# A change to a kernel

A Trainium2 kernel in raw Bass. Each change is traced through the code before it is run; then its result is given, and at the end why.

## The inputs

From the reference program:

~~~python
kernel_name = 'mk_cond_seq_d2_seqx_r8_b1f871'
~~~

The reference program's inputs, by name, type and shape:

~~~text
x: float32 [2, 512, 128]
cond_1024: float32 [2, 128]
L0_cond_norm1_w: float32 [128]
L0_cond_film1_w: float32 [128, 256]
L0_cond_film1_b: float32 [256]
L0_cond_q_w: float32 [128, 128]
L0_cond_q_b: float32 [128]
L0_cond_k_w: float32 [128, 128]
L0_cond_k_b: float32 [128]
L0_cond_v_w: float32 [128, 128]
L0_cond_v_b: float32 [128]
L0_cond_proj_w: float32 [128, 128]
L0_cond_proj_b: float32 [128]
L0_cond_norm2_w: float32 [128]
L0_cond_film2_w: float32 [128, 256]
L0_cond_film2_b: float32 [256]
L0_cond_mlp_w1: float32 [128, 512]
L0_cond_mlp_b1: float32 [512]
L0_cond_mlp_w2: float32 [512, 128]
L0_cond_mlp_b2: float32 [128]
L1_cond_W_ada: float32 [128, 128]
L1_cond_b_ada: float32 [128]
L1_cond_ln1_g: float32 [128]
L1_cond_ln1_b: float32 [128]
L1_cond_Wqkv: float32 [3072, 128]
L1_cond_qn_g: float32 [64]
L1_cond_qn_b: float32 [64]
L1_cond_kn_g: float32 [64]
L1_cond_kn_b: float32 [64]
L1_cond_Wout: float32 [128, 1024]
L1_cond_mlp_g: float32 [128]
L1_cond_mlp_b: float32 [128]
L1_cond_Wgate: float32 [8, 128]
L1_cond_fc1s: float32 [8, 512, 128]
L1_cond_b1s: float32 [8, 512]
L1_cond_fc2s: float32 [8, 128, 512]
L1_cond_b2s: float32 [8, 128]
~~~

## The kernel

This version passes the check below. Parts that the changes do not touch are left out, as marked.

~~~python
from contextlib import ExitStack
import concourse.bass as bass
from concourse import mybir
P = 128
F32 = mybir.dt.float32
F32R = mybir.dt.float32r
BF16 = mybir.dt.bfloat16
I32 = mybir.dt.int32
ALU = mybir.AluOpType
ACT = mybir.ActivationFunctionType
AX = mybir.AxisListType.X
BYTES = {F32: 4, F32R: 4, BF16: 2, I32: 4}
# ... lines 13 to 19 left out
def wait(eng, semaphore, value):
    if isinstance(value, int) and value <= 0:
# ... lines 22 to 25 left out
def film_attention_then_expert_choice(
# ... lines 27 to 30 left out
    B, N, D = x.shape
    TOK = B * N
    TC = TOK // P
    NC = N // P
# ... lines 35 to 41 left out
    CAP = TOK // E
    DC = DD // P
    UNITS = H * B
    PER = 4
    STEPS = UNITS // PER
# ... lines 47 to 49 left out
    CANDS = (1 << DIGIT) - 1
    DIGITS = BITS // DIGIT
    NOWHERE = 255.0
    assert D == P and CAP == P and B == 2 and NC == 4 and HD == 64 and HC == DC == 4 and E == 8
    ctx = ExitStack()
    with ctx:
        class Area:
            def __init__(self, start):
                self.at = start
            def __call__(self, name, shape, dt=F32):
                size = BYTES[dt]
                for n in shape[1:]:
                    size *= n
                t = nc.alloc_sbuf_tensor_at(name, shape, dt, offset=self.at)
                self.at += (size + 31) // 32 * 32
                return t
        def sem(name):
# ... lines 67 to 73 stand in the diff
        ident = keep("ident", [P, P])
        ones_bf = keep("ones_bf", [P, P], BF16)
        before_bf = keep("before_bf", [P, P], BF16)
        iota_row = keep("iota_row", [P, P])
        minus_half = keep("minus_half", [P, TC])
        centring = keep("centring", [P, P])
        minus_ident = keep("minus_ident", [P, P], F32R)
        shift = keep("shift", [P, TC])
        early_rows = keep("early_rows", [EARLY, P])
        late_rows = keep("late_rows", [NROWS - EARLY, P])
        cols = keep("cols", [P, NROWS])
        affine = keep("affine", [P, 3, 2, B])
        silu = keep("silu", [P, 3, B])
        x_att = keep("x_att", [P, TC, D])
        wout_T = keep("wout_T", [P, KC, D])
        wgate_T = keep("wgate_T", [P, E])
        table_call = keep("table_call", [P, 2])
# ... lines 91 to 97 left out
        h_T = early("h_T", [P, TOK])
        h_hi = early("h_hi", [P, TOK], F32R)
        h_lo = early("h_lo", [P, TOK], F32R)
        fc_start = early.at
        sq0 = early("sq0", [P, TC, D])
        xn = early("xn", [P, TC, D])
        mlp_start = early.at
        qT0 = early("qT0", [P, TOK])
        kT0 = early("kT0", [P, TOK])
        v0 = early("v0", [P, TC, D])
        oT0 = early("oT0", [P, TOK])
        u0 = Area(mlp_start)("u0", [P, HC, TOK])
        x_mid = early("x_mid", [P, TC, D])
        p0 = early("p0", [P, 2, N])
# ... lines 112 to 146 left out
        v_s = loop("v_s", [P, PER, NC, D])
        kq32 = loop("kq32", [P, 2, N // 2])
        q_s = loop("q_s", [P, 2, 2, N], F32R)
        k_s = loop("k_s", [P, 2, 2, N], F32R)
        k_low = loop("k_low", [P, 2, 2, N], F32R)
        negmax = loop("negmax", [P, 4])
        probs = loop("probs", [P, 2, N])
# ... lines 154 to 159 left out
        onehot_T = moe("onehot_T", [P, E, TOK], F32R)
# ... lines 161 to 163 left out
        xa_T = moe2("xa_T", [P, TOK])
# ... lines 165 to 169 left out
        sum_T = Area(area_start + 16 * E * D)("sum_T", [P, TOK])
# ... lines 171 to 190 left out
        w_rows = Area(area_start + 20 * E * D)("w_rows", [E, 2, N])
# ... lines 192 to 201 left out
        norm_in, norm_sq, norm_ss, norm_rstd, norm_done, norm_T, h_act, h_dve, h_split = (
            sem(n) for n in ("norm_in", "norm_sq", "norm_ss", "norm_rstd", "norm_done", "norm_T",
                             "h_act", "h_dve", "h_split"))
# ... lines 205 to 213 left out
        qkv_done, sq_done, ss_done, rstd_done, normed, v_taken, v_placed = (
            sem(n) for n in ("qkv_done", "sq_done", "ss_done", "rstd_done", "normed", "v_taken", "v_placed"))
        kqT_done, kq_affine, highs_done, lows_done, q_hi_moved, split_done, o_normed = (
            sem(n) for n in ("kqT_done", "kq_affine", "highs_done", "lows_done", "q_hi_moved", "split_done",
# ... lines 218 to 220 left out
        scores_done, max_done, exp_done, probsT_done, probs_copied, pv_done = (
            sem(n) for n in ("scores_done", "max_done", "exp_done", "probsT_done", "probs_copied", "pv_done"))
        xaT_done, xaT_act, xaT_dve, logits_done, logits_sub, gate_exp, gate_ready = (
            sem(n) for n in ("xaT_done", "xaT_act", "xaT_dve", "logits_done", "logits_sub", "gate_exp",
                             "gate_ready"))
        tn_means, tn_ss, tn_scale, tn_done, tn_high, tn_diff, tn_split = (
            sem(n) for n in ("tn_means", "tn_ss", "tn_scale", "tn_done", "tn_high", "tn_diff", "tn_split"))
        digit_step, cmp_done, count_done = sem("digit_step"), sem("cmp_done"), sem("count_done")
        masks_ready, ranks_done, taken_ready, slots_done, slots_ready, hots_done, gate_split = (
            sem(n) for n in ("masks_ready", "ranks_done", "taken_ready", "slots_done", "slots_ready",
                             "hots_done", "gate_split"))
        fcT_done, fcT_copied = sem("fcT_done"), sem("fcT_copied")
        xg_done, xg_ready, wslot_done, wslot_ready, hotT_done, hotT_copied = (
            sem(n) for n in ("xg_done", "xg_ready", "wslot_done", "wslot_ready", "hotT_done",
                             "hotT_copied"))
        w_rows_done, w_rows_copied = sem("w_rows_done"), sem("w_rows_copied")
        sum_copied, sumT_done = sem("sum_copied"), sem("sumT_done")
# ... lines 238 to 246 stand in the diff
        def kq_from(p):
# ... lines 248 to 262 stand in the diff
                return () if p is None else ((p, p),)
            return ((u + ahead, j + ahead),) if c == chunk else ()
        def attended(b):
            return UNITS - (B - 1 - b) * PER // B
        QK_BANKS, WOUT_BANKS, V_BANKS = 2 * KC // 4, KC // 4, H // 4
        W_BANKS = QK_BANKS + WOUT_BANKS + V_BANKS
        SPLITS = QK_BANKS + V_BANKS
        def weight_bank(n):
            return bank[7] if n < QK_BANKS + WOUT_BANKS else bank[5 + n % 2]
        def weight_part(t, n):
            if n < QK_BANKS:
                kind, h0 = (1, 0)[n * 4 // KC], n * 8 % H
                return t[:, h0:h0 + 8, kind * HD:kind * HD + HD]
            m = n - QK_BANKS - WOUT_BANKS
            h0 = m // 2 * 8
            return t[:, h0:h0 + 8, 2 * HD:2 * HD + D].rearrange("p (k t) d -> p t k d", t=2)[:, m % 2, :, :]
        def weight_psum(n):
# ... lines 280 to 292 left out
        for name, halves in (("kq_g", (kn_g, qn_g)), ("kq_b", (kn_b, qn_b))):
            r = late_at(name)
            for half, v in enumerate(halves):
                late_loads.append((late_rows[r:r + 1, half * HD:half * HD + HD], v.rearrange("(a d) -> a d", a=1)))
        block = ctx.enter_context(nc.Block())
        @block.sync
        def _(sp):
            for dst, src in early_loads:
                sp.dma_start(dst, src).then_inc(early_in, 16)
            sp.dma_start(film1[:, :], film1_w).then_inc(film1_in, 16)
            for t, src in ((wq0, q_w), (wk0, k_w), (wv0, v_w)):
                sp.dma_start(t[:, :], src).then_inc(qkv_in, 16)
            for t, src in ((vb0, v_b), (pb0, proj_b), (mb0, mlp_b2)):
                sp.dma_start(t[:, :], src.rearrange("(a d) -> a d", a=1).to_broadcast([P, D]))\
                  .then_inc(bcast_in, 16)
            sp.dma_start(wada[:, :], W_ada).then_inc(wada_in, 16)
            for dst, src in late_loads:
                sp.dma_start(dst, src).then_inc(late_in, 16)
            sp.dma_start(film2[:, :], film2_w).then_inc(film2_in, 16)
            sp.dma_start(wp0[:, :], proj_w).then_inc(proj_in, 16)
            sp.dma_start(w10[:, :], mlp_w1).then_inc(mlp_in, 16)
            sp.dma_start(w20[:, :, :], mlp_w2.rearrange("(c p) d -> p c d", p=P)).then_inc(mlp_in, 16)
# ... lines 315 to 321 stand in the diff
            sp.dma_start(b2_all[:, :, :], b2s.unsqueeze(0).to_broadcast([P, E, D])).then_inc(fc_in, 16)
            for half in range(2):
                sp.wait_ge(final_ready, half + 1)
                sp.dma_start(out[half].rearrange("(c p) d -> p c d", p=P),
                             final[:, half * NC:half * NC + NC, :]).then_inc(stored, 16)
            sp.wait_ge(stored, 32)
        @block.gpsimd
        def _(pool):
            steps = [0]
            def link(ins):
                steps[0] += 1
                ins.then_inc(pool_step, 1)
                pool.wait_ge(pool_step, steps[0])
            link(pool.memset(ident[:, :], 0.0))
            pool.affine_select(out=ident[:, :], in_=ident[:, :], compare_op=ALU.not_equal, fill=1.0, base=0,
                               pattern=[[-1, P]], channel_multiplier=1).then_inc(consts, 1)
            pool.memset(minus_half[:, :], -0.5).then_inc(consts, 1)
# ... lines 339 to 361 left out
            bias = lambda t: t[:, :].unsqueeze(1).to_broadcast([P, TC, D])
            pool.tensor_tensor(x_in[:, :, :], x_in[:, :, :], bias(pb0), ALU.add).then_inc(xpb_ready, 1)
# ... lines 364 to 371 left out
            def piece_scale(p, lows_before):
                wait(pool, ss_done, p + 1)
                wait(pool, normed, p)
                wait(pool, lows_done, 2 * lows_before)
                pool.tensor_tensor(qk_rstd[:, :, :].rearrange("p c t -> p (c t)"),
                                   qk_ms[:, :, :].rearrange("p c t -> p (c t)"),
                                   minus_half[:, 0:2 * NC], ALU.pow).then_inc(rstd_done, 1)
            def piece_low(p, p_in, scales_before):
                wait(pool, highs_done, p + 1)
                wait(pool, rstd_done, scales_before)
                wait(pool, scores_done, group_unused(p, p_in))
                for lo, dst in ((HD, q_s), (0, k_low)):
                    hi = lo + HD
                    pool.tensor_tensor(piece_at(dst, p_in, lo, hi), kq32[lo:hi, :, :],
                                       piece_at(k_s, p_in, lo, hi).bitcast(F32), ALU.subtract)\
                        .then_inc(lows_done, 1)
            def body(i, last=False):
                for j in range(PER):
                    u = i * PER + j
                    if not (last and j >= PER - 3):
                        piece_scale(u + 3, u + 2)
                    if not (last and j >= PER - 2):
                        piece_low(u + 2, j + 2, UNITS if last else u + 4)
            piece_scale(0, 0)
            piece_scale(1, 0)
            at = slice(NC, TC)
            pool.wait_ge(centre_ready, 1)
            pool.tensor_tensor(xn[:, at, :], x_att[:, at, :], spread(centre[:, at], [P, NC, D]), ALU.add)\
# ... lines 400 to 411 stand in the diff
            pool.wait_ge(tn_ss, TC)
            link(pool.tensor_scalar(meansq[:, :], sumsq[:, :], 1.0 / D, EPS1, ALU.mult, ALU.add))
            link(pool.tensor_tensor(rstd[:, :], meansq[:, :], minus_half[:, :], ALU.pow))
            pool.tensor_tensor(shift[:, :], centre[:, :], rstd[:, :], ALU.mult).then_inc(tn_scale, 1)
        @block.scalar
        def _(act):
            act.dma_start(x_in[:, :, :], x.rearrange("b (c p) d -> p (b c) d", p=P)).then_inc(x_loaded, 16)
            act.dma_start(wqkv_raw[:, :, :], Wqkv.rearrange("(c p) d -> p c d", p=P)).then_inc(wqkv_in, 16)
            act.wait_ge(x_loaded, 16)
            def square(src, b):
                act.activation(sq0[:, b * NC:b * NC + NC, :], src[:, b * NC:b * NC + NC, :], ACT.Square)\
                   .then_inc(norm_sq, 1)
            square(x_in, 0)
            square(x_in, 1)
            act.wait_ge(cols_ready, 1)
            act.activation(silu[:, 0, :], cols[:, 0:B], ACT.Exp, scale=-1.0).then_inc(cond_exp, 1)
            def into_h(k):
                act.wait_ge(norm_T, 2 * k + 1)
                if k < 2:
                    act.wait_ge(affine_ready, k + 1)
                act.activation(h_T[:, 0:N], bank[1][:, :], ACT.Identity, bias=affine[:, k, 1, 0:1],
                               scale=affine[:, k, 0, 0:1]).then_inc(h_act, 1)
            into_h(0)
            for b in range(B):
                act.wait_ge(qkv0_done, 3 * b + 2)
                act.activation(kT0[:, b * N:b * N + N], bank[5 + b][:, :], ACT.Identity, bias=col("k_b"))\
# ... lines 438 to 451 left out
            for g in range(TC):
                act.wait_ge(max0_done, g + 1)
                wait(act, pT0_done, g - 1)
                act.activation(p0[:, g % 2, :], bank[1 + g % 2][:, :], ACT.Exp, bias=soft0[:, g, 0:1],
# ... lines 456 to 471 left out
            def gelu0(n):
                b, c = n // HC, n % HC
                act.wait_ge(u0_done, n + 1)
                act.activation(u0[:, c, b * N:b * N + N], bank[3 + n % 2][:, :], ACT.Gelu,
                               bias=col("mlp_b1", c)).then_inc(gelu0_done, 1)
# ... lines 477 to 483 left out
            square(xn, 0)
            for n in range(HC, 2 * HC):
                gelu0(n)
            act.wait_ge(norm_T, 5)
            for half in range(2):
                act.activation(h_T[:, half * (N // 2):(half + 1) * (N // 2)],
                               bank[1][:, half * (N // 2):(half + 1) * (N // 2)], ACT.Identity,
                               bias=affine[:, 2, 1, 0:1], scale=affine[:, 2, 0, 0:1]).then_inc(h_act, 1)
            act.activation(table_call[:, 0:1], minus_half[:, 0:1], ACT.Exp)
            def piece_in(p, p_in):
                wait(act, qkv_done, p + 1)
                wait(act, sq_summed, p)
                qkv = in_banks(p)
                act.activation(qk_sq[:, :, :, :].rearrange("p c t d -> p c (t d)"), qkv[:, :, 0:2 * HD],
                               ACT.Square).then_inc(sq_done, 1)
                wait(act, v_placed, p - 1)
                act.activation(v_new[:, p_in % 2, :, :], qkv[:, :, 2 * HD:2 * HD + D], ACT.Copy)\
                   .then_inc(v_taken, 1)
# ... lines 502 to 508 left out
            def piece_affine(p):
                wait(act, kqT_done, p + 1)
                if not (isinstance(p, int) and p == 1):
                    wait(act, lows_done, 2 * p)
                act.activation(kq_from(p).rearrange("p h n -> p (h n)"), bank[5][:, :], ACT.Identity,
                               bias=col("kq_b"), scale=col("kq_g")).then_inc(kq_affine, 1)
# ... lines 515 to 523 left out
            def chunk_exp(g, u, c, j):
# ... lines 525 to 528 left out
                act.activation(probs[:, c % 2, :], bank[c % 2][:, :], ACT.Exp, bias=negmax[:, c:c + 1],
                               accum_out=row_sum[:, j % 2, c:c + 1]).then_inc(exp_done, 1)
            def copy_probs(g, c):
                wait(act, probsT_done, g + 1)
                wait(act, pv_done, g - 1)
                act.activation(probs_T[:, c % 2, :, :].rearrange("p c n -> p (c n)"), bank[2 + c % 2][:, :],
                               ACT.Copy).then_inc(probs_copied, 1)
            def body(i, first=False, last=False):
                for j in range(PER):
                    u = i * PER + j
                    start = first and j == 0
                    for c in range(NC):
                        g = u * NC + c
                        if not (last and j >= PER - 3):
                            for p, p_in in due("enter", first, u, j, c, 0, 3):
                                piece_in(p, p_in)
                        if not (last and j >= PER - 2):
                            for p, _ in due("affine", first, u, j, c, 1, 2):
                                piece_affine(p)
# ... lines 548 to 557 stand in the diff
            piece_in(0, 0)
            piece_in(1, 1)
            piece_place(0, 0)
            piece_place(1, 1)
            piece_affine(0)
            q_high(0)
            piece_affine(1)
            act.wait_ge(norm_in, 2)
# ... lines 566 to 572 stand in the diff
            body(STEPS - 1, last=True)
            copy_probs(UNITS * NC - 2, 0)
            copy_probs(UNITS * NC - 1, 1)
            for b in range(B):
                act.wait_ge(o_normed, attended(b))
                for t in range(b * NC, b * NC + NC):
                    act.activation(tn_sq[:, t, :], x_att[:, t, :], ACT.Identity, scale=-1.0 / D,
                                   accum_out=centre[:, t:t + 1]).then_inc(tn_means, 1)
                if b == 0:
                    act.wait_ge(xaT_done, 1)
                    act.activation(xa_T[:, 0:N], bank[6], ACT.Copy).then_inc(xaT_act, 1)
            act.wait_ge(logits_sub, 1)
            act.activation(gate_x[:, :, :], gate_x[:, :, :], ACT.Exp).then_inc(gate_exp, 1)
            act.activation(table_call[:, 1:2], minus_half[:, 0:1], ACT.Gelu_apprx_tanh)
            act.wait_ge(tn_means, TC)
            for t in range(TC):
                act.activation(tn_sq[:, t, :], x_att[:, t, :], ACT.Square, bias=centre[:, t:t + 1],
# ... lines 590 to 597 left out
            for t in range(TC):
                act.activation(tn[:, t, :], x_att[:, t, :], ACT.Identity, bias=shift[:, t:t + 1],
                               scale=rstd[:, t:t + 1]).then_inc(tn_done, 1)
            for half in range(2):
                at = slice(half * NC, half * NC + NC)
                act.wait_ge(tn_done, NC * (half + 1))
# ... lines 604 to 614 left out
            for c in range(TC):
                if c == TC - 1:
                    for q in range(2):
                        act.wait_ge(xg_done, q + 1)
                        act.activation(xg[:, 4 * q:4 * q + 4, :].rearrange("p e n -> p (e n)"),
                                       bank[1 + q][:, :], ACT.Identity, bias=col("mlp_b"),
                                       scale=col("mlp_g")).then_inc(xg_ready, 1)
# ... lines 622 to 626 left out
            for e in range(E):
                act.wait_ge(fc1_done, e + 1)
                wait(act, fc2_done, e - 1)
                for c in range(DC):
                    last = act.activation(ug[:, e % 2, c, :], bank[1 + e % 2][:, c * CAP:c * CAP + CAP],
                                          ACT.Gelu_apprx_tanh, bias=col("b1s", e * DC + c))
                last.then_inc(gelu_done, 1)
            act.wait_ge(sum_done, 1)
            act.activation(sum_T[:, 0:N], bank[7], ACT.Copy).then_inc(sum_copied, 1)
        @block.vector
        def _(dve):
# ... lines 638 to 642 left out
            def sum_squares(k, b):
                dve.wait_ge(norm_sq, 2 * k + b + 1)
                at = slice(b * NC, b * NC + NC)
                dve.tensor_reduce(sumsq[:, at], sq0[:, at, :], AX, ALU.add).then_inc(norm_ss, 1)
            def scaled(k, b, src):
                dve.wait_ge(norm_rstd, 2 * k + b + 1)
                at = slice(b * NC, b * NC + NC)
                dve.tensor_tensor(xn[:, at, :], src[:, at, :], spread(rstd[:, at], [P, NC, D]), ALU.mult)\
                   .then_inc(norm_done, 1)
            def into_h(k):
                dve.wait_ge(norm_T, 2 * k + 2)
                dve.tensor_scalar(h_T[:, N:TOK], bank[2][:, :], affine[:, k, 0, 1:2], affine[:, k, 1, 1:2],
                                  ALU.mult, ALU.add).then_inc(h_dve, 1)
            sum_squares(0, 0)
            sum_squares(0, 1)
# ... lines 658 to 663 left out
            scaled(0, 0, x_in)
            def film_affine(k, film, fb, w):
                link(dve.tensor_scalar(affine[:, k, 0, :], film[:, 0:B], col(fb), 1.0, ALU.add, ALU.add))
                dve.tensor_scalar(affine[:, k, 0, :], affine[:, k, 0, :], col(w), None, ALU.mult)
                link(dve.tensor_scalar(affine[:, k, 1, :], film[:, B:2 * B], col(fb, 1), None, ALU.add))
# ... lines 669 to 671 left out
            scaled(0, 1, x_in)
# ... lines 673 to 678 left out
            def late_affine():
                dve.wait_ge(ada_done, 1)
                film_affine(1, bank[0], "film2_b", "norm2_w")
                for b in range(B):
                    dve.tensor_copy(affine[:, 2, 0, b:b + 1], col("ln1_g"))
                link(dve.tensor_scalar(affine[:, 2, 1, :], bank[0][:, 8:8 + B], col("b_ada"), col("ln1_b"),
# ... lines 685 to 688 left out
            for b in range(B):
                dve.wait_ge(qkv0_done, 3 * b + 1)
                dve.tensor_scalar(qT0[:, b * N:b * N + N], bank[3 + b][:, :], col("q_b"), float(D) ** -0.5,
# ... lines 692 to 696 left out
            def attended0(b):
                dve.wait_ge(o0_done, NC * (b + 1))
                dve.tensor_copy(oT0[:, b * N:b * N + N], bank[5 + b][:, :]).then_inc(o0_copied, 1)
# ... lines 700 to 730 left out
            sum_squares(1, 0)
            attended0(1)
            scaled(1, 0, x_mid)
            batch_out0(1)
            weights_low(QK_BANKS + WOUT_BANKS)
            sum_squares(1, 1)
            weights_low(QK_BANKS + WOUT_BANKS + 1)
            scaled(1, 1, x_mid)
# ... lines 739 to 748 left out
            def split_h(lo, hi):
                at = slice(lo, hi)
                link(dve.tensor_copy(h_hi[:, at], h_T[:, at]))
                dve.tensor_tensor(h_lo[:, at], h_T[:, at], h_hi[:, at].bitcast(F32), ALU.subtract)\
                   .then_inc(h_split, 1)
# ... lines 754 to 756 left out
            dve.tensor_tensor(xn[:, at, :], x_att[:, at, :], spread(centre[:, at], [P, NC, D]), ALU.add)\
               .then_inc(norm_in, 1)
            sum_squares(2, 0)
            scaled(2, 0, xn)
            for half in range(2):
                dve.wait_ge(h_act, 3 + half)
                split_h(half * (N // 2), (half + 1) * (N // 2))
            def piece_ss(p):
                wait(dve, sq_done, p + 1)
                dve.tensor_reduce(qk_ss[:, :, :], qk_sq[:, :, :, :], AX, ALU.add).then_inc(sq_summed, 1)
                wait(dve, sq_summed, p + 1)
                wait(dve, rstd_done, p)
                dve.tensor_scalar(qk_ms[:, :, :], qk_ss[:, :, :], 1.0 / HD, EPS1, ALU.mult, ALU.add)\
                   .then_inc(ss_done, 1)
            def piece_norm(p, p_in):
                wait(dve, rstd_done, p + 1)
                wait(dve, v_taken, p + 1)
                wait(dve, kqT_done, p - 1)
                dve.tensor_tensor(qk_n[:, p_in % 2, :, :, :],
                                  in_banks(p)[:, :, 0:2 * HD].rearrange("p c (t d) -> p c t d", d=HD),
                                  spread(qk_rstd[:, :, :], [P, NC, 2, HD]), ALU.mult).then_inc(normed, 1)
            def piece_high(p, p_in):
                wait(dve, kq_affine, p + 1)
# ... lines 780 to 782 left out
                if isinstance(p, int) and p < 2:
# ... lines 784 to 786 left out
            def piece_low(p, p_in):
                wait(dve, lows_done, 2 * p + 2)
                wait(dve, q_hi_moved, p + 1)
                dve.tensor_copy(piece_at(k_s, p_in, HD, P), piece_at(k_s, p_in, 0, HD).bitcast(F32))\
                   .then_inc(split_done, 1)
            def lows_here(p):
                for lo, dst in ((HD, q_s), (0, k_low)):
                    hi = lo + HD
                    dve.tensor_tensor(piece_at(dst, p, lo, hi), kq_from(p)[lo:hi, :, :],
                                      piece_at(k_s, p, lo, hi).bitcast(F32), ALU.subtract).then_inc(lows_done, 1)
# ... lines 797 to 800 left out
            def unit_out(u, slot, b):
                o = bank[4][:, :].rearrange("p (c d) -> p c d", d=D)
                wait(dve, pv_done, 4 * u + 4)
                dve.reciprocal(o_rec[:, :], row_sum[:, slot, :]).then_inc(o_rec_done, 1)
                wait(dve, o_rec_done, u + 1)
                wait(dve, o_normed, u)
                for c in range(NC):
                    at = x_att[:, b * NC + c, :]
                    last = dve.scalar_tensor_tensor(out=at, in0=o[:, c, :], scalar=o_rec[:, c:c + 1], in1=at,
                                                    op0=ALU.mult, op1=ALU.add)
                last.then_inc(o_normed, 1)
            def body(i, first=False, last=False):
                for j in range(PER):
                    u = i * PER + j
                    start = first and j == 0
                    for c in range(NC):
                        g = u * NC + c
# ... lines 818 to 830 stand in the diff
                        if not (last and j >= PER - 3):
                            for p, _ in due("total", first, u, j, c, 0, 3):
                                piece_ss(p)
# ... lines 834 to 843 stand in the diff
            dve.wait_ge(ss_done, 1)
            piece_ss(1)
            piece_norm(0, 0)
            block_out(1)
            dve.tensor_scalar(centre[:, NC:TC], centre[:, NC:TC], 1.0 / D, None, ALU.mult).then_inc(centre_ready, 1)
# ... lines 849 to 857 stand in the diff
            body(STEPS - 1, last=True)
            unit_out(UNITS - 1, 1, B - 1)
            dve.wait_ge(o_normed, UNITS)
            for c in range(CANDS):
                start = (c + 1) << (BITS - DIGIT)
                dve.memset(offset[:, 0, c, :], float(start)).then_inc(digit_step, 1)
                dve.memset(cand[:, c, :], start).then_inc(digit_step, 1)
            dve.memset(thr[:, :], 0).then_inc(digit_step, 1)
            dve.wait_ge(xaT_done, 2)
            dve.tensor_copy(xa_T[:, N:TOK], bank[6]).then_inc(xaT_dve, 1)
            logits = bank[7][:, 0:TC * E].rearrange("p (c e) -> p c e", e=E)
            dve.wait_ge(logits_done, 1)
            link(dve.tensor_reduce(gate_m[:, 0, :], logits, AX, ALU.max))
            dve.tensor_tensor(gate_x[:, :, :], logits, spread(gate_m[:, 0, :], [P, TC, E]), ALU.subtract)\
               .then_inc(logits_sub, 1)
            dve.wait_ge(gate_exp, 1)
            link(dve.tensor_reduce(gate_m[:, 0, :], gate_x[:, :, :], AX, ALU.add))
# ... lines 875 to 879 left out
            def settle(n, slot):
                done = INITS + OPS * n
                dve.wait_ge(digit_step, done - 1)
                for half in range(2):
                    at = slice(half * NC, half * NC + NC)
# ... lines 885 to 901 left out
                with nc.allow_low_precision(reason="whole numbers, at most 7 times a power of two"):
# ... lines 903 to 962 left out
            dve.tensor_copy(sum_T[:, N:TOK], bank[5][:, :]).then_inc(sum_copied, 1)
            for half in range(2):
                dve.wait_ge(sumT_done, half + 1)
                dve.tensor_tensor(final[:, half * NC:half * NC + NC, :], x_att[:, half * NC:half * NC + NC, :],
                                  bank[1 + half][:, :].rearrange("p (c d) -> p c d", d=D), ALU.add)\
                   .then_inc(final_ready, 1)
        @block.tensor
        def _(pe):
            def turn4(dst, srcs):
                for n, s in enumerate(srcs):
                    last = pe.transpose(dst[:, n * P:n * P + P], s, ident[:, :])
                return last
# ... lines 975 to 981 left out
                    last = pe.matmul(dst[:, B * part:B * part + B], w[:, part * D:part * D + D],
                                     cols[:, 0:B], start=True, stop=True)
                return last
            film_products(bank[4], film1).then_inc(film1_done, 1)
            def late_turns():
                pe.wait_ge(late_in, 16 * len(late_loads))
                pe.wait_ge(wada_in, 16)
                pe.wait_ge(v0_ready, 2)
                pe.transpose(bank[0][:, 0:NROWS - EARLY], late_rows[:, :],
                             ident[0:NROWS - EARLY, 0:NROWS - EARLY])
                pe.transpose(bank[0][:, P:2 * P], wada[:, :], ident[:, :]).then_inc(cols_T, 1)
            def late_products():
                pe.wait_ge(cols_ready, 2)
                pe.wait_ge(film2_in, 16)
                pe.wait_ge(silu_ready, 1)
                film_products(bank[0], film2)
                pe.matmul(bank[0][:, 8:8 + B], wada_T[:, :], silu[:, 2, :], start=True, stop=True)\
# ... lines 999 to 1005 stand in the diff
            pe.wait_ge(qkv_in, 48)
            pe.wait_ge(affine_ready, 1)
            pe.wait_ge(h_act, 1)
            for b in range(B):
                hb = h_T[:, b * N:b * N + N]
                if b == 1:
                    pe.wait_ge(h_dve, 1)
                pe.matmul(bank[3 + b][:, :], wq0[:, :], hb, start=True, stop=True).then_inc(qkv0_done, 1)
                pe.matmul(bank[5 + b][:, :], wk0[:, :], hb, start=True, stop=True).then_inc(qkv0_done, 1)
                for c in range(NC):
                    last = pe.matmul(bank[(7, 0)[b]][:, c * D:c * D + D],
                                     h_T[:, (b * NC + c) * P:(b * NC + c + 1) * P], wv0[:, :],
                                     start=True, stop=True)
                last.then_inc(qkv0_done, 1)
            def scores0(g):
                b = g // NC
# ... lines 1022 to 1024 left out
                pe.matmul(bank[1 + g % 2][:, :], qT0[:, g * P:g * P + P], kT0[:, b * N:b * N + N],
                          start=True, stop=True).then_inc(s0_done, 1)
            def turn0(g):
# ... lines 1028 to 1031 left out
                turn4(bank[3 + g % 2], [p0[:, g % 2, c * P:c * P + P] for c in range(NC)]).then_inc(pT0_done, 1)
# ... lines 1033 to 1049 left out
            def make_weights(n):
# ... lines 1051 to 1055 left out
                elif n <= QK_BANKS + WOUT_BANKS:
# ... lines 1057 to 1062 left out
                elif n < QK_BANKS + WOUT_BANKS:
# ... lines 1064 to 1066 left out
                    last = turn4(dst, [wout[:, (at + c) * P:(at + c + 1) * P] for c in range(4)])
# ... lines 1068 to 1098 left out
            def up0(n):
                b, c = n // HC, n % HC
                wait(pe, gelu0_done, n - 1)
                pe.matmul(bank[3 + n % 2][:, :], w10[:, c * P:c * P + P], h_T[:, b * N:b * N + N],
# ... lines 1103 to 1112 left out
                    last.then_inc(y0_done, 1)
            turn_norm(1, 0)
            pe.wait_ge(mlp_in, 32)
            pe.wait_ge(h_act, 2)
            for n in range(HC):
                up0(n)
            turn_norm(1, 1)
            down0(0, range(NC))
            for n in range(QK_BANKS + WOUT_BANKS + 2, W_BANKS):
                make_weights(n)
            pe.wait_ge(w_split, SPLITS)
            pe.transpose(bank[6][:, 0:E], wgate[:, :], ident[0:E, 0:E]).then_inc(wT_done, 1)
            pe.wait_ge(h_dve, 2)
            for n in range(HC, 2 * HC):
                up0(n)
            turn_norm(2, 0)
            down0(1, range(NC // 2))
# ... lines 1130 to 1142 stand in the diff
            def turn_piece(p, p_in):
                wait(pe, normed, p + 1)
                wait(pe, kq_affine, p)
                turn4(bank[5], [qk_n[:, p_in % 2, 2 * c + h, :, :].rearrange("p t d -> p (t d)")
                                for h in range(2) for c in range(2)]).then_inc(kqT_done, 1)
            def scores(g, u, c, j):
                if c == 0:
                    wait(pe, split_done, u + 2 - j % 2)
                wait(pe, exp_done, g - 1)
                at, slot, h = slice(c * P, c * P + P), j // 2, j % 2
                pe.matmul(bank[c % 2][:, :], q_s[:, slot, h, at], k_s[:, slot, h, :], start=True, stop=False)
                pe.matmul(bank[c % 2][:, :], q_s[:, slot, h, at], k_low[:, slot, h, :],
                          start=False, stop=True).then_inc(scores_done, 1)
            def turn_probs(g, c):
                wait(pe, exp_done, g + 1)
                wait(pe, probs_copied, g - 1)
                turn4(bank[2 + c % 2], [probs[:, c % 2, k * P:k * P + P] for k in range(NC)])\
                    .then_inc(probsT_done, 1)
            def mix(g, u, c, slot):
                wait(pe, probs_copied, g + 1)
                if c == 0:
                    wait(pe, v_placed, u + 2 - slot % 2)
                    wait(pe, o_normed, u)
                for k in range(NC):
                    last = pe.matmul(bank[4][:, c * D:c * D + D], probs_T[:, c % 2, k, :],
                                     v_s[:, slot, k, :], start=(k == 0), stop=(k == NC - 1))
                last.then_inc(pv_done, 1)
            def body(i, first=False, last=False):
                for j in range(PER):
                    u = i * PER + j
# ... lines 1173 to 1189 stand in the diff
                            back = u if c == 3 else u - 1
                            mix(g - 3, back, (c + 1) % NC, j if c == 3 else (j - 1) % PER)
            project(0, 0, 0)
            pe.wait_ge(h_split, 2)
            project(1, 1, 0)
# ... lines 1195 to 1200 stand in the diff
            body(STEPS - 1, last=True)
            G = UNITS * NC
            turn_probs(G - 2, 0)
            mix(G - 3, UNITS - 1, 1, PER - 1)
            turn_probs(G - 1, 1)
            mix(G - 2, UNITS - 1, 2, PER - 1)
            mix(G - 1, UNITS - 1, 3, PER - 1)
            def turn_tokens(b):
                pe.wait_ge(o_normed, attended(b))
                if b:
                    pe.wait_ge(xaT_act, 1)
                turn4(bank[6], [x_att[:, b * NC + c, :] for c in range(NC)]).then_inc(xaT_done, 1)
            def logits(b):
                pe.wait_ge((xaT_act, xaT_dve)[b], 1)
                for c in range(b * NC, b * NC + NC):
                    last = pe.matmul(bank[7][:, c * E:c * E + E], xa_T[:, c * P:c * P + P], wgate_T[:, :],
                                     start=True, stop=True)
# ... lines 1218 to 1223 left out
            def turn_experts(n):
# ... lines 1225 to 1227 left out
                turn4(bank[1 + n % 4], src).then_inc(fcT_done, 1)
# ... lines 1229 to 1268 left out
            for c in range(TC):
# ... lines 1270 to 1279 left out
                for q in range(2):
                    if c:
                        pe.wait_ge(hotT_copied, 2 * c - 1 + q)
                    turn4(bank[5 + q], [onehot[:, c, 4 * q + e, :].bitcast(F32) for e in range(4)])\
# ... lines 1284 to 1315 left out
            def scatter(e):
# ... lines 1317 to 1319 left out
                for b, dst in enumerate((bank[7], bank[5])):
                    for n, part in enumerate((y_hi, y_lo)):
                        last = pe.matmul(dst[:, :], part[:, e, :], onehot_T[:, e, b * N:b * N + N],
# ... lines 1323 to 1343 left out
            for b in range(B):
                pe.wait_ge(sum_copied, b + 1)
                turn4(bank[1 + b], [sum_T[:, (b * NC + c) * P:(b * NC + c + 1) * P] for c in range(NC)])\
# ... lines 1347 to 1367 left out
~~~

## The check

Each version is built for the chip and then run in the instruction-level simulator with its race detector on. The run must end, and the outputs must be finite and agree with the reference within bounds. A version can fail by a data race, a semaphore race, a deadlock, NaN or inf, wrong values, a read of memory that it has not written, or a refusal by the build. The simulator fills memory that was never written with NaN and refuses most reads of bytes that still belong to an earlier tile.

## Change 1, to the kernel above

~~~diff
--- before.py
+++ after.py
@@ -67,7 +67,9 @@
             return ctx.enter_context(nc.semaphore(name))
         pair0 = ctx.enter_context(nc.psum_tensor("pair0", [P, 2, 512], F32))
         bank = [pair0[:, 0, :], pair0[:, 1, :]]
-        bank += [ctx.enter_context(nc.psum_tensor(f"bank{i}", [P, 512], F32)) for i in range(2, 6)]
+        bank += [ctx.enter_context(nc.psum_tensor(f"bank{i}", [P, 512], F32)) for i in range(2, 4)]
+        pair4 = ctx.enter_context(nc.psum_tensor("pair4", [P, 2, 512], F32))
+        bank += [pair4[:, 0, :], pair4[:, 1, :]]
         pair = ctx.enter_context(nc.psum_tensor("pair", [P, 2, 512], F32))
         bank += [pair[:, 0, :], pair[:, 1, :]]
         keep = Area((nc.sbuf_base + 31) // 32 * 32)
@@ -238,9 +240,10 @@
         fc1_done, gelu_done, fc2_done, y_ready, sum_done, final_ready, stored = (
             sem(n) for n in ("fc1_done", "gelu_done", "fc2_done", "y_ready", "sum_done", "final_ready",
                              "stored"))
+        def banks_of(p):
+            return {1: pair0, 3: pair4}.get(p, pair) if isinstance(p, int) else pair
         def in_banks(p):
-            two = pair0 if isinstance(p, int) and p == 1 else pair
-            return two[:, :, :].rearrange("p a (c w) -> p (a c) w", c=2)
+            return banks_of(p)[:, :, :].rearrange("p a (c w) -> p (a c) w", c=2)
         def piece_at(t, p_in, lo=0, hi=P):
             half = p_in % 2 * (N // 2)
             return t[lo:hi, p_in // 2 % 2, :, half:half + N // 2]
@@ -248,15 +251,15 @@
             return probs[:, 0, :].rearrange("p (h n) -> p h n", h=2) if isinstance(p, int) and p == 1 else kq32[:, :, :]
         def group_unused(p, p_in):
             return 4 * (p - 2) if p_in % 2 == 0 else 4 * (p - 3)
-        OPENING = dict(turn={(1, 0): 2, (1, 2): 3, (2, 2): 4, (3, 1): 5},
-                       project={(0, 3): 2, (1, 0): 3, (1, 3): 4, (2, 2): 5, (3, 1): 6, (3, 3): 7},
-                       enter={(1, 0): 2, (1, 1): 3, (2, 0): 4, (2, 3): 5, (3, 2): 6},
-                       affine={(1, 1): 2, (1, 3): 3, (2, 3): 4, (3, 2): 5},
-                       place={(1, 1): 2, (1, 3): 3, (2, 3): 4, (3, 3): 5},
-                       total={(0, 3): 2, (1, 1): 3, (2, 0): 4, (2, 3): 5, (3, 2): 6},
-                       norm={(0, 3): 2, (1, 2): 3, (2, 1): 4, (3, 0): 5, (3, 3): 6},
-                       high={(1, 1): 2, (1, 3): 3, (2, 3): 4, (3, 2): 5},
-                       low={(1, 3): 2, (3, 0): 4, (3, 3): 5})
+        OPENING = dict(turn={(0, 3): 2, (1, 0): 3, (2, 0): 4, (3, 0): 5},
+                       project={(0, 3): 4, (1, 3): 5, (2, 3): 6, (3, 3): 7},
+                       enter={(1, 0): 4, (2, 0): 5, (3, 0): 6},
+                       affine={(1, 0): 2, (1, 1): 3, (2, 1): 4, (3, 1): 5},
+                       place={(0, 3): 2, (1, 3): 3, (2, 3): 4, (3, 3): 5},
+                       total={(1, 0): 4, (2, 0): 5, (3, 0): 6},
+                       norm={(0, 1): 3, (1, 2): 4, (2, 2): 5, (3, 2): 6},
+                       high={(1, 0): 2, (1, 1): 3, (2, 1): 4, (3, 1): 5},
+                       low={(1, 2): 2, (1, 3): 3, (2, 3): 4, (3, 3): 5})
         def due(step, opening, u, j, c, chunk, ahead):
             if opening:
                 p = OPENING[step].get((j, c))
@@ -315,7 +318,7 @@
             sp.dma_start(wout[:, :], Wout).then_inc(wout_in, 16)
             sp.dma_start(wgate[:, :], Wgate).then_inc(wout_in, 16)
             sp.wait_ge(qkv_done, 1)
-            sp.wait_ge(h_split, 3)
+            sp.wait_ge(h_split, 4)
             sp.wait_ge(wT_copied, W_BANKS + 1)
             sp.dma_start(fc1_raw[:, :, :, :], fc1s.rearrange("e (c p) d -> p e c d", p=P)).then_inc(fc_in, 16)
             sp.dma_start(fc2_raw[:, :, :], fc2s.rearrange("e d h -> d e h")).then_inc(fc_in, 16)
@@ -400,12 +403,7 @@
                 .then_inc(norm_in, 1)
             norm_scale(2, 1, EPS1)
             piece_scale(2, 2)
-            piece_scale(3, 2)
-            piece_low(2, 2, 4)
-            piece_scale(4, 4)
-            for p in (4, 5):
-                piece_scale(p + 1, p)
-                piece_low(p, p, p + 2)
+            body(0)
             with pool.Fori(1, STEPS - 1) as i:
                 body(i)
             body(STEPS - 1, last=True)
@@ -548,10 +546,6 @@
                         if not (start and c < 2):
                             copy_probs(g - 2, c)
                         chunk_exp(g, u, c, j)
-                        if start and c == 0:
-                            act.wait_ge(norm_T, 6)
-                            act.activation(h_T[:, N:TOK], bank[5][:, :], ACT.Identity, bias=affine[:, 2, 1, 1:2],
-                                           scale=affine[:, 2, 0, 1:2]).then_inc(h_act, 1)
                         if not (last and j >= PER - 2):
                             for p, p_in in due("place", first, u, j, c, 3, 2):
                                 piece_place(p, p_in)
@@ -566,7 +560,14 @@
             square(xn, 1)
             k_low_beside(0)
             q_high(1)
+            act.wait_ge(norm_T, 6)
+            for half in range(2):
+                at = half * (N // 2)
+                act.activation(h_T[:, N + at:N + at + N // 2], bank[2][:, at:at + N // 2], ACT.Identity,
+                               bias=affine[:, 2, 1, 1:2], scale=affine[:, 2, 0, 1:2]).then_inc(h_act, 1)
             k_low_beside(1)
+            piece_in(2, 2)
+            piece_in(3, 3)
             body(0, first=True)
             with act.Fori(1, STEPS - 1) as i:
                 body(i)
@@ -818,13 +819,6 @@
                         if c == 3 and not start:
                             unit_out(u - 1, (j + 1) % 2, (j + 3) // 2 % 2)
                         chunk_max(g, c)
-                        if start and c == 0:
-                            scaled(2, 1, xn)
-                        if start and c == 1:
-                            dve.wait_ge(h_act, 5)
-                            split_h(N, TOK)
-                        if first and j == 1 and c == 3:
-                            piece_low(2, 2)
                         if not (last and j >= PER - 2):
                             for p, p_in in due("high", first, u, j, c, 1, 2):
                                 piece_high(p, p_in)
@@ -834,10 +828,7 @@
                         if not (last and j >= PER - 3):
                             for p, p_in in due("norm", first, u, j, c, 2, 3):
                                 piece_norm(p, p_in)
-                        if first and j == 1 and c == 3:
-                            lows_here(3)
-                            piece_low(3, 3)
-                        elif not (last and j >= PER - 2):
+                        if not (last and j >= PER - 2):
                             for p, p_in in due("low", first, u, j, c, 3, 2):
                                 piece_low(p, p_in)
             piece_ss(0)
@@ -849,9 +840,17 @@
             piece_norm(1, 1)
             piece_high(0, 0)
             lows_here(0)
+            sum_squares(2, 1)
             piece_high(1, 1)
-            sum_squares(2, 1)
+            scaled(2, 1, xn)
             lows_here(1)
+            for half in range(2):
+                dve.wait_ge(h_act, 5 + half)
+                split_h(N + half * (N // 2), N + (half + 1) * (N // 2))
+            piece_ss(2)
+            dve.wait_ge(ss_done, 3)
+            piece_ss(3)
+            piece_norm(2, 2)
             body(0, first=True)
             with dve.Fori(1, STEPS - 1) as i:
                 body(i)
@@ -999,7 +998,7 @@
                   .then_inc(ada_done, 1)
             def turn_norm(k, b):
                 pe.wait_ge(norm_done, 2 * k + b + 1)
-                turn4(bank[5 if k == 2 and b else 1 + b], [xn[:, b * NC + c, :] for c in range(NC)])\
+                turn4(bank[1 + b], [xn[:, b * NC + c, :] for c in range(NC)])\
                     .then_inc(norm_T, 1)
             turn_norm(0, 0)
             turn_norm(0, 1)
@@ -1130,13 +1129,13 @@
             pe.wait_ge(h_split, 1)
             pe.wait_ge(wT_copied, W_BANKS + 1)
             def project(p, p_in, head):
-                if not (isinstance(p, int) and p == 1):
+                if not (isinstance(p, int) and p in (1, 3)):
                     wait(pe, normed, p)
                     wait(pe, v_taken, p)
                 for c in range(2):
                     at = (p_in // 2 % 2 * NC + p_in % 2 * 2 + c) * P
                     for n, (h_part, w_part) in enumerate(((h_hi, w_hi), (h_hi, w_lo), (h_lo, w_hi))):
-                        last = pe.matmul((pair0 if isinstance(p, int) and p == 1 else pair)[:, c, :], h_part[:, at:at + P],
+                        last = pe.matmul(banks_of(p)[:, c, :], h_part[:, at:at + P],
                                          w_part[:, bass.ds(head, 2), :].rearrange("p h w -> p (h w)"),
                                          start=(n == 0), stop=(n == 2))
                 last.then_inc(qkv_done, 1)
@@ -1173,17 +1172,12 @@
                     for c in range(NC):
                         g = u * NC + c
                         scores(g, u, c, j)
-                        if first and j == 0 and c == 1:
-                            pe.wait_ge(kq_affine, 2)
-                            turn_norm(2, 1)
                         if not (last and j >= PER - 2):
                             for p, p_in in due("turn", first, u, j, c, 0, 2):
                                 turn_piece(p, p_in)
                         if not (first and j == 0 and c < 2):
                             turn_probs(g - 2, c % 2)
                         if not last:
-                            if first and j == 0 and c == 3:
-                                pe.wait_ge(h_split, 3)
                             for p, p_in in due("project", first, u, j, c, 3, 4):
                                 project(p, p_in, p // PER * 2 if first else 2 * i + 2)
                         if not (first and j == 0 and c < 3):
@@ -1195,6 +1189,12 @@
             down0(1, range(NC // 2, NC))
             turn_piece(0, 0)
             turn_piece(1, 1)
+            turn_norm(2, 1)
+            pe.wait_ge(h_split, 3)
+            project(2, 2, 0)
+            pe.wait_ge(kq_affine, 2)
+            pe.wait_ge(h_split, 4)
+            project(3, 3, 0)
             body(0, first=True)
             with pe.Fori(1, STEPS - 1) as i:
                 body(i)
~~~

### Trace

1. The hunks, in diff order.
- PSUM: `bank4` and `bank5` become the halves of `pair4`. Eight banks are in use as before.
- `banks_of(p)`: piece 1 uses `pair0`, piece 3 uses `pair4` (banks 4 and 5), all others use `pair` (banks 6 and 7).
- `OPENING`: new places for every step of body(0).
- sync: waits `h_split` 4 instead of 3.
- gpsimd: the hand-written opening becomes `body(0)`.
- scalar: `h_T[:, N:TOK]` is made before the body, in two halves from bank 2. `piece_in(2)` and `piece_in(3)` are added before the body.
- vector: `scaled(2,1)`, two `split_h` calls, `piece_ss(2)`, `piece_ss(3)` and `piece_norm(2,2)` move before the body. The special cases inside it go.
- tensor: `turn_norm(2,1)` writes bank 2. `project(2)` and `project(3)` come before the body, and project(3) skips the `normed`/`v_taken` waits.

2. Do the second-half normalisation counts close? ACT `square(xn, 1)` is the sixth `norm_sq`; DVE `sum_squares(2, 1)` consumes it. GpSimd `norm_scale(2, 1, EPS1)` precedes its `piece_scale(2, 2)`. `scaled(2, 1, xn)` gives `norm_done` 6, PE turns into bank 2 and gives `norm_T` 6. ACT produces `h_act` 5 and 6, matching `dve.wait_ge(h_act, 5 + half)`. DVE makes `h_split` 3 and 4. The chain has no backward edge.

3. Is bank 2 free around this turn? PE earlier passed `pe.wait_ge(h_dve, 2)`, after DVE read the previous bank 2 turn. The next printed write is `turn_probs(0)` at (0,2), which waits `exp_done` 1, and ACT issues that exp after its two `h_T` activations. The ACT queue is strict FIFO, and its completed exp also follows work that waited on v_taken and on later `h_split`-dependent products. The banks of `down0` are left out and are not judged.

4. Are the projected tokens ready? project(2): `at` starts at token 512 and covers two blocks, to 767. `split_h(N, N+256)` is `h_split` 3, which PE waits for. project(3) covers 768 to 1023, and PE waits `h_split` 4. The sync wait of 4 covers both halves before the fc load overlays anything.

5. Pre-body pieces 2 and 3. project(2) waits `normed` 2 and `v_taken` 2. piece_in(2) needs `qkv_done` 3 and `sq_summed` 2. piece_ss(2) waits `rstd_done` 2 and gives `ss_done` 3. GpSimd piece_scale(2,2) needs `ss_done` 3, `normed` 2 and `lows_done` 4 (two from each `lows_here`), giving `rstd_done` 3. piece_in(3) needs `qkv_done` 4 and `sq_summed` 3. piece_ss(3) needs `rstd_done` 3, and piece_norm(2) then gives `normed` 3. GpSimd `body(0)`, j=0, runs piece_scale(3,2): `ss_done` 4, `normed` 3, `lows_done` 4, giving `rstd_done` 4. All are reachable.

6. Does body(0) deadlock? DVE (0,1) norm 3 needs `rstd_done` 4, `v_taken` 4 and `kqT_done` 2: available. PE (0,3) turn 2 needs `normed` 3; project 4 needs `normed` 4, available after DVE (0,1). ACT (1,0) takes piece 4 and affine 2 (`kqT_done` 3, `lows_done` 4). DVE (1,0) does high 2 and total 4. GpSimd piece_low(2,2,4) waits `highs_done` 3, and `lows_done` reaches 6. piece_scale(4,3) has `ss_done` 5, `normed` 4, `lows_done` 6. ACT (1,1) affine 3 waits `lows_done` 6. GpSimd piece_low(3,3,5) waits `highs_done` 4 and `rstd_done` 5. DVE (1,2) low 2 and (1,3) low 3 give `split_done` 4, which scores at (2,0) require. At j=2, piece_low(4,4,6) waits `scores_done` 8, reached by PE at (1,3). No cycle appears. At j=3 the last piece numbers are 6 (scale) and 5 (low), so trip i=1 begins with 7 and 6, as the generic code expects.

7. Bank 4 holds the first half of piece 3. Its last reader is piece_norm(3) on DVE at (0,1). The next writer is `mix(0)` on PE at (0,3). In that chunk PE first issues project(4), which carries `wait(pe, normed, p)` with p = 4. That wait is piece_norm(3) itself, so bank 4 is ordered.

8. Bank 5 holds the second half of piece 3. `in_banks(3)` reads `pair4[:, 0:2, :]`, so piece_norm(3) reads bank 5 also. The next writer is `turn4(bank[5], ...)` in turn_piece(2), placed at (0,3) by `turn={(0, 3): 2, ...}`. Within a PE chunk the order is scores, turn, turn_probs, project, mix. The `normed` 4 wait of project(4) therefore comes after this write.

9. Does turn_piece(2) itself wait enough? Its waits are `wait(pe, normed, p + 1)` = 3 and `wait(pe, kq_affine, p)` = 2. `normed` 3 is piece_norm(2), issued before the body. piece_norm(3) is the increment to 4. Neither wait covers it.

10. Could an earlier PE wait imply it? scores(3) waits `exp_done` 2, i.e. the exp of chunk 1, which uses the negated maximum of chunk 1. On DVE at (0,1), `chunk_max(1, 1)` comes first and piece_norm(3) after it, so that chain stops just before piece_norm(3). A wait on chunk_max(2) would cover it, but that needs `exp_done` 3, which PE meets only at scores(4) or at turn_probs(2). turn_probs(0) at (0,2) needs `exp_done` 1 only. `split_done` 2 at (0,0) is from before the body. The exact waits in `chunk_exp` and `chunk_max` are left out, but the printed exp calls have no visible need for piece 3's normalisation.

11. Could the ACT reads help? piece_in(3) completes its bank 5 reads before the exp chain, so only the DVE read is open. That read covers about 1024 elements per partition with a PSUM input, while PE needs only one exp and two matmuls before the four transposes. Overlap is plausible. It is TensorE-write against VectorE-read on the same bank and quadrants, which the Trainium skill's PSUM page calls a collision that nothing arbitrates. If the turn lands first, piece 3 is normalised from wrong data.

12. Other bank 5 uses: project(3) overwrites piece 1's turn after `kq_affine` 2, which is its ACT reader. turn_piece(3) at (1,0) waits `kq_affine` 3 and `normed` 4. Both close. qk_n slot 1: piece_norm(3) waits `kqT_done` 2, so turn 1 has read it.

13. Ranking: no deadlock and no operand problem appears in the printed lines. The one open pair is the piece_norm(3) read of bank 5 against the turn_piece(2) write of bank 5. The forecast is that the race detector reports this PSUM access first. The residual doubt lies in the unprinted waits of `chunk_exp` and `chunk_max`.

Verdict before the run: it fails with a data race (chance of passing: 14 in 100).

### Result

The version failed with a data race.

~~~text
PsumBankConflict: PSUM bank conflict (core 0): PE WRITE(pair4) and the earlier DVE READ(pair4) both use PSUM bank 5, partitions 0-31, and nothing orders them: the earlier instruction is DVE instruction #107 and engine PE is only synchronized with DVE instructions through #106.
Prior Instruction I-1435 : DVE TensorTensor wait:S[kqT_done]>=2 out=[dt.float32@qk_n_112_set+512:[[1024, 128], [1, 512]]] in=[dt.float32@pair4_set:[[1024, 128], [256, 4], [1, 128]], dt.float32@qk_rstd_111_set:[[8, 128], [1, 8], [0, 64]]] op=AluOpType.mult  update:S[normed]++1
Current Instruction I-2426 :  PE Matmult wait:S[kq_affine]>=2 out=[dt.float32@pair4_set+512:[[1024, 128], [1, 128]]] in=[dt.float32@ident_49_set:[[128, 128], [1, 128]], dt.float32@qk_n_112_set:[[1024, 128], [1, 128]]] start_tensor_calc=True stop_tensor_calc=True is_transpose=True tile_size=(128, 128) tile_position=(0, 0) 
~~~

## Trying a fix

Steps 8 and 9 found this: DVE #107 is `piece_norm(3)` (`qk_n` slot 1, reads `pair4`), and PE, synchronized through #106, writes bank 5 in `turn_piece(2)`. That turn must wait for `normed` 4; requiring it there keeps the new `OPENING` schedule. Bank 4 is already covered.

~~~diff
--- before.py
+++ after.py
@@ -1141,5 +1141,5 @@
                 last.then_inc(qkv_done, 1)
             def turn_piece(p, p_in):
-                wait(pe, normed, p + 1)
+                wait(pe, normed, p + (2 if isinstance(p, int) and p == 2 else 1))
                 wait(pe, kq_affine, p)
                 turn4(bank[5], [qk_n[:, p_in % 2, 2 * c + h, :, :].rearrange("p t d -> p (t d)")
~~~

PE now meets `normed` 4 before it turns piece 2, so both the DVE read and, through its `v_taken` 4 wait, the ACT reads of `pair4` are ordered first. `piece_norm(3)` needs only `rstd_done` 4, `v_taken` 4 and `kqT_done` 2, none of which depends on this turn, so no cycle arises. The next `normed` increment needs `kqT_done` 3. The remaining risk is a later fault hidden in unprinted lines; the printed counts close. Chance of passing: 87 in 100.

The patched version passed the check.

The run confirms that no fault remains that the check can find; the patched version was not run on a chip. The patch cures the race: piece 2's turn now follows the norm that reads bank 5. It gives up letting that turn and `turn_probs(1)` run ahead of this norm, while `project(4)` waited for it already. Placing `project` of piece 4 at (0, 2) would likewise put the `normed` 4 wait ahead of the turn; that is untested.

## Why change 1 failed

The deciding rule is the Trainium skill's PSUM page: TensorE and VectorE must not access one bank and quadrant together. A chip raises an error, and colliding reads mostly return wrong data. An early turn would also overwrite piece 3 before it is normalised. The timing on a chip is not run.

Before the change piece 3 landed in `pair`, so no projection was read from bank 5; there only ACT's `piece_affine` read the turned pieces, and `kq_affine` covered it.

The trace in hindsight. The trace's forecast was right. Steps 8 to 10 decided it, and they hold.

Step 11 is false in "about 1024 elements per partition": the message's input pattern is 4 by 128, so 512, of which 256 lie in bank 5.

Step 3 closes bank 2 by ACT queue order. PE's waits for `h_split` 3 and 4, reached only after `h_act` 5 and 6, close it more firmly.

Steps 3, 10 and 13 leave or lean on omitted lines. The failing run settles the doubt over `chunk_exp` and `chunk_max`: no hidden wait orders the pair. The patched version's pass shows that the check finds no fault around `down0` and bank 2 either.

To carry over. When a piece is given a new PSUM landing pair, list for each of its banks the last reader and the next writer separately, and check that the wait covering that reader is issued before that writer; here bank 4's wait came in time and bank 5's did not.
